# A change to a kernel

A Trainium2 kernel in raw Bass. Each change is traced through the code before it is run; then its result is given, and at the end why.

## The kernel

This version passes the check below. Parts that the changes do not touch are left out, as marked.

~~~python
import concourse.bass as bass
from concourse import mybir
from contextlib import ExitStack
def build_gnn(nc, x, src, dst, src_dense, dst_dense, edge_pairs, edge_last, W1, b1, g1, be1, W2, b2, Wu, bu, gn, bn, M1, c1, M2, c2, out):
    f32, bf16, f16, i32 = mybir.dt.float32, mybir.dt.bfloat16, mybir.dt.float16, mybir.dt.int32
    ALU = mybir.AluOpType
    ACT = mybir.ActivationFunctionType
    X = mybir.AxisListType.X
    XY = mybir.AxisListType.XY
    EPS = 1e-5
    N, F = x.shape
    ED = edge_last.shape[1]
    BLOCKS, BC = src.shape[1], src.shape[2]
    EB = 128 * BC
    UN = 5
    ROUNDS = BLOCKS // UN
    WIN = 64
    WINDOWS = -(-N // WIN)
    H = M1.shape[1]
    HS = H // 128
    TP = max(t for t in range(1, 129) if N % t == 0)
    T = N // TP
    Q = 4
    CH = 20 if T % 20 == 0 else Q
    CHUNKS = T // CH
    BQ = CH // Q
    PAIRS = -(-BC // 2)
    DENSE, GC = src_dense.shape[1], src_dense.shape[2]
    GP = -(-GC // 2)
    PW = 12
    GW = 128
    BANKS = -(-BLOCKS // 512)
# ... lines 33 to 39 stand in the diff
        def sb(name, shape, dt=f32):
            return ctx.enter_context(nc.sbuf_tensor(name, shape, dt))
        def region(name, size):
            left = [sb(name, [128, size // 4]), 0]
            def view(shape, dt=f32):
                count = 1
                for n in shape[1:]:
                    count *= n
                words = (count * (2 if dt in (bf16, f16) else 4) + 3) // 4
                part = left[0][0:shape[0], left[1]:left[1] + words]
                left[1] += words
                assert left[1] <= size // 4, (name, left[1] * 4, size)
                if dt != f32:
                    part = part.bitcast(dt)[:, 0:count]
                if len(shape) > 2:
                    names = "abcd"[:len(shape) - 1]
# ... lines 56 to 69 stand in the diff
        base_int = sb("base_int", [1, BLOCKS], i32)
        flag = sb("flag", [1, 1], i32)
        worst = sb("worst", [128, 8])
        worst_row = sb("worst_row", [1, 1])
        number_i = sb("number_i", [128, 1], i32)
        number = sb("number", [128, 1])
        keys_all = sb("keys_all", [128, DENSE + 1, 2 * GC], f16)
        keys = sb("keys", [128, 2 * GC])
        held_all = sb("held_all", [128, DENSE])
        at_int = sb("at_int", [1, DENSE, GP], i32)
# ... lines 80 to 85 left out
        m1 = sb("m1", [F, H])
        m2 = sb("m2", [128, HS, F])
        gcol = sb("gcol", [128, 2])
        c1col = sb("c1col", [128, HS])
        rows = sb("rows", [1, 5, F])
        b2rep = sb("b2rep", [3, BC, F], bf16)
        ones_b = sb("ones_b", [3, 128], bf16)
        gb = sb("gb", [128, 2, F])
        ones = sb("ones", [1, 128])
        ident = sb("ident", [128, 128])
        winf = sb("winf", [128, BC, WIN], bf16)
        keyf = sb("keyf", [128, PW * T], f16)
        lowf = sb("lowf", [128, TP], f16)
        wbase = sb("wbase", [128, 1])
        reln = sb("reln", [128, BC])
        dst_n = sb("dst_n", [128, BC], i32)
        stat = sb("stat", [TP, 4, CH])
        idx = sb("idx", [128, UN, BC], i32)
# ... lines 104 to 125 stand in the diff
        dst_all = view([128, BLOCKS, BC], i32)
        src_d = view([128, DENSE, GC], i32)
        dst_d = view([128, DENSE, GC], i32)
        base_row = view([1, BLOCKS])
        pair_row = view([1, DENSE, GP])
        base_all = view([128, BLOCKS])
        b2part = view([1, 3, F], bf16)
        b2left = view([1, 2, F])
        offs = view([128, DENSE, GP])
        again()
        key_f = view([128, DENSE, GC])
        low_f = view([128, DENSE, GC])
        again()
        ea = view([2 * ED, UN, PAIRS * 128])
        zb = view([128, UN, BC, F])
        zn = view([128, 2, 2 * PAIRS, F])
        sq = view([128, 2, BC, F])
        hT = view([128, UN, PAIRS * 128])
        msg = view([128, UN, BC, F])
        again()
        hparts = view([TP, T, 3, F], bf16)
        ps = ctx.enter_context(nc.psum_tensor("ps", [128, 8, 512], f32))
        zp, tp, mp, ag = ([ps[:, 2 * k + i, :] for i in range(2)] for k in range(4))
# ... lines 149 to 154 stand in the diff
        def per_tile(a, n):
            return a.unsqueeze(1).broadcast_to([a.shape[0], n, a.shape[1]])
        NORM = 15
        def wait(eng, semaphore, value):
            if not isinstance(value, int) or value > 0:
                eng.wait_ge(semaphore, value)
        def repeated(eng, count, body):
            body(0)
            with eng.Fori(1, count) as g:
                body(g)
# ... lines 165 to 197 left out
        s_dstep = sem("setup_vector_steps")
# ... lines 199 to 215 left out
        with nc.Block() as block:
            @block.sync
            def _(sp):
# ... lines 219 to 244 left out
                def chunk(g):
                    wait(sp, s_prc, BQ * g + BQ)
                    sp.dma_start(ptab_t[:, bass.ds(g * CH, CH), :], prow[:, :, :]).then_inc(s_ps, 16)
# ... lines 248 to 251 left out
            def _(pool):
                pool.iota(iot[:, :], [[1, 128]], base=0, channel_multiplier=-1).then_inc(s_iota, 1)
                pool.iota(wint[:, :, :], [[0, BC], [1, WIN]], base=0, channel_multiplier=0).then_inc(s_iota, 1)
                pool.iota(number_i[:, :], [[0, 1]], base=0, channel_multiplier=1).then_inc(s_iota, 1)
                pool.iota(key_i[:, :], [[1, max(PW * T, TP)]], base=0, channel_multiplier=0).then_inc(s_iota, 1)
                def chunk(g):
                    for q in range(BQ):
                        wait(pool, s_cp, BQ * g + q + 1)
                        pool.tensor_copy(cT[:, bass.ds(g * (CH * TP) + q * Q * TP, Q * TP)],
                                         cols[:, q % 2, :]).then_inc(s_cT, 1)
                repeated(pool, CHUNKS, chunk)
            @block.vector
            def _(v):
# ... lines 265 to 294 left out
                def chunk(g):
                    xg = xs[:, bass.ds(g * CH, CH), :]
                    v.tensor_reduce(stat[:, 0, :], xg, X, ALU.add).then_inc(s_norm, 1)
                    wait(v, s_norm, NORM * g + 1)
                    v.tensor_scalar(stat[:, 1, :], stat[:, 0, :], 1.0 / F, None, ALU.mult).then_inc(s_norm, 1)
                    wait(v, s_norm, NORM * g + 2)
                    wait(v, s_pad, g)
                    v.tensor_tensor(xc[:, :, :], xg, bcast(stat[:, 1, :], F), ALU.subtract).then_inc(s_cen, 1)
                    wait(v, s_sqd, g + 1)
                    v.tensor_reduce(stat[:, 2, :], sqc[:, :, :], X, ALU.add).then_inc(s_norm, 1)
                    wait(v, s_norm, NORM * g + 3)
                    rstd(v, stat[:, 2, :], stat[:, 3, :], stat[:, 0, :], s_norm, NORM * g + 3)
                    wait(v, s_cen, 2 * g + 1)
                    v.tensor_tensor(xc[:, :, :], xc[:, :, :], bcast(stat[:, 3, :], F), ALU.mult).then_inc(s_cen, 1)
# ... lines 309 to 313 left out
                for k in range(BANKS):
                    lo, n = 512 * k, min(512, BLOCKS - 512 * k)
# ... lines 316 to 321 left out
                for k in range(GBANKS):
                    lo, hi = k * PER, min((k + 1) * PER, DENSE)
# ... lines 324 to 347 left out
                v.tensor_scalar(low_f[:, :, :], src_d[:, :, :], 1.0 / TP, -(TP - 1) / 2 / TP,
                                ALU.mult, ALU.add).then_inc(s_dstep, 1)
                v.wait_ge(s_dstep, nb + 15)
                v.tensor_scalar(low_f[:, :, :], low_f[:, :, :], float(3 << 22), float(3 << 22),
                                ALU.add, ALU.subtract).then_inc(s_dstep, 1)
                v.wait_ge(s_dstep, nb + 16)
                v.scalar_tensor_tensor(key_f[:, :, :], key_f[:, :, :], float(T), low_f[:, :, :],
                                       ALU.mult, ALU.add).then_inc(s_dstep, 1)
                v.wait_ge(s_dstep, nb + 17)
                v.scalar_tensor_tensor(low_f[:, :, :], low_f[:, :, :], float(-TP), src_d[:, :, :],
                                       ALU.mult, ALU.add).then_inc(s_dstep, 1)
                v.wait_ge(s_dstep, nb + 18)
                v.tensor_copy(keys_all[:, 0:DENSE, 0:GC], key_f[:, :, :]).then_inc(s_fin, 1)
                v.tensor_copy(keys_all[:, 0:DENSE, GC:2 * GC], low_f[:, :, :]).then_inc(s_fin, 1)
                v.memset(keys_all[:, DENSE, :], 0.0).then_inc(s_fin, 1)
                v.tensor_scalar(at_int[:, :, :], offs[0:1, :, :], float(T), None, ALU.mult).then_inc(s_dstep, 1)
# ... lines 364 to 366 left out
                v.tensor_scalar(held_all[:, :], offs[:, :, GP - 1], number[:, 0:1], float(PW),
                                ALU.subtract, ALU.add).then_inc(s_dstep, 1)
                v.wait_ge(s_dstep, nb + 21)
                v.tensor_scalar(held_all[:, :], held_all[:, :], 0.0, None, ALU.is_gt).then_inc(s_dstep, 1)
                v.tensor_reduce(worst_row[:, :], zp[0][0:1, 0:128], X, ALU.max).then_inc(s_dstep, 1)
                v.wait_ge(s_dstep, nb + 23)
                v.tensor_scalar(flag[:, :], worst_row[:, :], 0.0, None, ALU.is_gt).then_inc(s_dstep, 1)
                v.wait_ge(s_bp, BANKS + 1)
                v.tensor_copy(gb[:, :, :], zp[1][:, 0:2 * F].rearrange("p (k f) -> p k f", k=2)).then_inc(s_dstep, 1)
            @block.scalar
            def _(a):
                a.wait_ge(s_const, 10)
                def chunk(g):
                    wait(a, s_cen, 2 * g + 1)
                    a.activation(sqc[:, :, :], xc[:, :, :], ACT.Square).then_inc(s_sqd, 1)
                    wait(a, s_cen, 2 * g + 2)
                    wait(a, s_padfree, g + 1)
                    a.activation(hpad[:, :, F:2 * F], xc[:, :, :], ACT.Relu).then_inc(s_pad, 1)
                    for q in range(BQ):
                        wait(a, s_tr, BQ * g + q + 1)
                        wait(a, s_cT, BQ * g + max(q - 1, 0))
                        a.activation(cols[:, q % 2, :], tp[q % 2][:, 0:Q * TP], ACT.Copy).then_inc(s_cp, 1)
                        wait(a, s_pr, BQ * g + q + 1)
                        if q == 0:
                            wait(a, s_ps, 16 * g)
                        a.activation(prow[:, q * Q:(q + 1) * Q, :],
                                     mp[q % 2][0:TP, 0:Q * F].rearrange("p (t f) -> p t f", t=Q),
                                     ACT.Copy).then_inc(s_prc, 1)
                repeated(a, CHUNKS, chunk)
            @block.tensor
            def _(pe):
# ... lines 398 to 400 left out
                def chunk(g):
                    wait(pe, s_pad, g + 1)
                    for q in range(BQ):
                        for t in range(Q):
                            mm = pe.transpose(tp[q % 2][:, t * TP:(t + 1) * TP], hpad[:, q * Q + t, :],
                                              ident[0:TP, 0:TP])
                        mm.then_inc(s_tr, 1)
                        wait(pe, s_cp, BQ * g + q + 1)
                        for t in range(Q):
                            o = mp[q % 2][0:TP, t * F:(t + 1) * F]
                            pe.matmul(o, ones[:, 0:TP], b1r[:, :], start=True, stop=False)
                            mm = pe.matmul(o, cols[F:2 * F, q % 2, t * TP:(t + 1) * TP],
                                           w1n[F:2 * F, :], start=False, stop=True)
                        mm.then_inc(s_pr, 1)
                        wait(pe, s_prc, BQ * g + q + 1)
                    pe.sem_inc(s_padfree, 1)
                repeated(pe, CHUNKS, chunk)
                pe.wait_ge(s_dstep, 15)
                for k in range(BANKS):
                    lo, n = 512 * k, min(512, BLOCKS - 512 * k)
                    pe.matmul(ag[k][:, 0:n], ones[:, :], base_row[:, lo:lo + n], start=True, stop=True).then_inc(s_bp, 1)
                for k in range(GBANKS):
                    lo, hi = k * PER, min((k + 1) * PER, DENSE)
                    pe.matmul(mp[k][:, 0:(hi - lo) * GP], ones[:, :],
                              pair_row[:, lo:hi, :].rearrange("o s q -> o (s q)"), start=True, stop=True).then_inc(s_g, 1)
                pe.matmul(zp[1][:, 0:2 * F], ones[:, :], rows[:, 2:4, :].rearrange("o k f -> o (k f)"),
                          start=True, stop=True).then_inc(s_bp, 1)
                pe.wait_ge(s_dstep, 16 + BANKS + 3 * GBANKS + 14)
                pe.transpose(zp[0][0:1, 0:128], worst[:, 6:7], ident[:, :]).then_inc(s_wt, 1)
        def gather(pool, table, n, j, done):
            for c in range(BC):
                pool.indirect_dma_start(
                    out=gat[:, j, c, :], out_offset=None, in_=table[:, :],
                    in_offset=bass.IndirectOffsetOnAxis(ap=idx[:, j, c:c + 1], axis=0)).then_inc(done, 16)
        def edge_products(pe, j):
            for k in range(PAIRS):
                two = 2 * k + 1 < BC
                mm = pe.matmul(zp[j % 2][:, 2 * k * F:(2 * k + 1 + two) * F],
                               ea[0:(1 + two) * ED, j, k * 128:(k + 1) * 128],
                               w1e[0:(1 + two) * ED, 0:(1 + two) * F], start=True, stop=True)
            return mm
        def transposes(pe, j):
            for k in range(PAIRS):
                mm = pe.transpose(tp[j % 2][:, k * 128:(k + 1) * 128],
                                  zn[:, j % 2, 2 * k:2 * k + 2, :].rearrange("p c f -> p (c f)"), ident[:, :])
            return mm
        def second_products(pe, j):
# ... lines 448 to 450 left out
            for k in range(BC // 2):
                mm = pe.matmul(o[:, k * 128:(k + 1) * 128], hT[:, j, k * 128:(k + 1) * 128], w2d[:, :],
                               start=False, stop=(k == PAIRS - 1), skip_group_check=True)
            if BC % 2:
                k = BC // 2
                mm = pe.matmul(o[:, k * 128:k * 128 + F], hT[0:F, j, k * 128:(k + 1) * 128],
                               w2d[0:F, 0:F], start=False, stop=True, skip_group_check=True)
            return mm
        def window_sums(pe, j, rows_of, to=ag):
            for c in range(BC):
                mm = pe.matmul(to[j % 2][0:F, 0:WIN], rows_of[:, c, :], oh[:, j, c, :],
# ... lines 462 to 474 left out
        def add_sums(v, n, j, of=ag):
            b = v.value_load(base_int[0:1, bass.ds(n, 1)], min_val=0, max_val=N)
            to = cT[0:F, bass.ds(b, WIN)]
# ... lines 478 to 512 left out
        with nc.Block() as block:
            @block.sync
            def _(sp):
                def step(r, j):
                    n = r * UN + j
                    wait(sp, g_ep, n - UN + 1)
                    load_edges(sp, n, j, g_ea[j])
                with sp.If(flagged(sp) == 0):
                    rounds(sp, step, 0)
            @block.gpsimd
            def _(pool):
                def step(r, j):
                    n = r * UN + j
                    wait(pool, g_idx, n + 1)
                    wait(pool, g_z, n - UN + 1)
                    wait_alone(pool, "gpsimd")
                    gather(pool, ptab, n, j, g_gat[j])
                with pool.If(flagged(pool) == 0):
                    rounds(pool, step, 0)
# ... lines 532 to 561 left out
            def _(a):
                def step(r, j):
# ... lines 564 to 571 left out
                    if there(n):
                        wait(a, g_t, n + 1)
                        wait(a, g_m, n + 1 - UN)
                        a.activation(hT[:, s, :], tp[s % 2][:, 0:PAIRS * 128], ACT.Silu,
                                     bias=gcol[:, 1:2], scale=gcol[:, 0:1]).then_inc(g_h, 1)
# ... lines 577 to 638 left out
        def general(layer, table):
# ... lines 640 to 657 left out
            def scalar(a):
                with a.Fori(0, BLOCKS) as n:
                    a.wait_ge(x_done, n + 1)
                    indices(a, n, 0).then_inc(x_idx, 1)
                    if layer == 0:
# ... lines 663 to 665 left out
                        a.activation(hT[:, 0, :], tp[0][:, 0:PAIRS * 128], ACT.Silu,
                                     bias=gcol[:, 1:2], scale=gcol[:, 0:1]).then_inc(x_h, 1)
# ... lines 668 to 689 left out
            def vector(v):
# ... lines 691 to 693 left out
                with v.Fori(0, BLOCKS) as n:
# ... lines 695 to 707 left out
                    with v.Fori(0, WINDOWS) as w:
# ... lines 709 to 717 left out
                        to = cT[0:F, bass.ds(w * WIN, WIN)]
# ... lines 719 to 724 left out
                def _(sp):
                    with sp.If(flagged(sp) != 0):
                        sync(sp)
                @block.gpsimd
                def _(pool):
                    with pool.If(flagged(pool) != 0):
                        gpsimd(pool)
                @block.tensor
                def _(pe):
                    with pe.If(flagged(pe) != 0):
                        tensor(pe)
                @block.scalar
                def _(a):
                    with a.If(flagged(a) != 0):
                        scalar(a)
                @block.vector
                def _(v):
                    with v.If(flagged(v) != 0):
                        vector(v)
# ... lines 744 to 749 left out
        u_q = sem("update_squared")
        u_h = sem("layer1_h_ready")
        u_hi = sem("h_high_part")
# ... lines 753 to 759 stand in the diff
            @block.gpsimd
            def _(pool):
                def chunk(g):
                    for q in range(BQ):
                        wait(pool, u_u, BQ * g + max(q - 1, 0))
                        pool.tensor_copy(cols[:, q % 2, :],
                                         cT[:, bass.ds(g * (CH * TP) + q * Q * TP, Q * TP)]).then_inc(u_w, 1)
                repeated(pool, CHUNKS, chunk)
            @block.tensor
            def _(pe):
                def chunk(g):
                    for q in range(BQ):
                        wait(pe, u_w, BQ * g + q + 1)
                        wait(pe, u_s, BQ * g + max(q - 1, 0))
                        for t in range(Q):
                            o = mp[q % 2][0:TP, t * F:(t + 1) * F]
                            pe.matmul(o, ones[:, 0:TP], rows[:, 1, :], start=True, stop=False)
                            mm = pe.matmul(o, cols[:, q % 2, t * TP:(t + 1) * TP], wu[:, :],
                                           start=False, stop=True)
                        mm.then_inc(u_u, 1)
                    wait(pe, u_h, g + 1)
                    for q in range(BQ):
                        wait(pe, u_cp, BQ * g + max(q - 1, 0))
                        wait_alone(pe, "tensor")
                        for t in range(Q):
                            mm = pe.transpose(tp[q % 2][0:F, t * TP:(t + 1) * TP], prow[:, q * Q + t, :],
# ... lines 786 to 789 left out
            def _(a):
                def chunk(g):
# ... lines 792 to 805 left out
                    a.activation(prow[:, :, :], xc[:, :, :], ACT.Relu).then_inc(u_h, 1)
                    part = hparts[:, bass.ds(g * CH, CH), :, :]
                    wait(a, u_h, g + 1)
                    a.activation(part[:, :, 0, :], prow[:, :, :], ACT.Copy).then_inc(u_hi, 1)
                    wait(a, u_left, g + 1)
                    a.activation(part[:, :, 1, :], sqc[:, :, :], ACT.Copy).then_inc(u_mid, 1)
                    for q in range(BQ):
                        wait(a, u_t, BQ * g + q + 1)
                        a.activation(cT[0:F, bass.ds(g * (CH * TP) + q * Q * TP, Q * TP)],
                                     tp[q % 2][0:F, 0:Q * TP], ACT.Copy).then_inc(u_cp, 1)
                repeated(a, CHUNKS, chunk)
            @block.vector
            def _(v):
                def norm(base, g, k):
                    v.tensor_reduce(stat[:, 0, :], xc[:, :, :], X, ALU.add).then_inc(u_v, 1)
# ... lines 821 to 824 left out
                    v.wait_ge(u_q, 2 * g + k + 1)
                    v.tensor_reduce(stat[:, 2, :], sqc[:, :, :], X, ALU.add).then_inc(u_v, 1)
                    v.wait_ge(u_v, base + 3)
# ... lines 828 to 834 stand in the diff
                    wait(v, u_v, g * (2 * NORM + 2) + NORM + 1)
                    v.tensor_tensor(xc[:, :, :], xc[:, :, :], per_tile(gb[0:TP, 0, :], CH), ALU.mult).then_inc(u_x, 1)
                    wait(v, u_x, 4 * g + 1)
                    v.tensor_tensor(xc[:, :, :], xc[:, :, :], per_tile(gb[0:TP, 1, :], CH), ALU.add).then_inc(u_x, 1)
                    wait(v, u_x, 4 * g + 2)
                    xg = xs[:, bass.ds(g * CH, CH), :]
                    v.tensor_tensor(xc[:, :, :], xg, xc[:, :, :], ALU.add).then_inc(u_x, 1)
                    wait(v, u_x, 4 * g + 3)
                    v.tensor_scalar(xg, xc[:, :, :], 1.0, None, ALU.mult).then_inc(u_x, 1)
                    wait(v, u_x, 4 * g + 4)
                    norm(g * (2 * NORM + 2) + NORM + 1, g, 1)
                    part = hparts[:, bass.ds(g * CH, CH), :, :]
# ... lines 847 to 851 left out
                repeated(v, CHUNKS, chunk)
            @block.sync
            def _(sp):
# ... lines 855 to 862 stand in the diff
        k_sum = sem("l1_window_summed")
        k_add = sem("l1_sums_added")
        d_zero = sem("counts_zeroed")
# ... lines 866 to 868 left out
        d_use = sem("columns_multiplied")
        d_first = sem("pair_first_node_added")
        d_copy = sem("pair_nodes_copied")
        d_sum = sem("group_summed")
        d_raw = sem("group_sums_copied")
        d_turn = sem("group_sums_turned")
        d_add = sem("group_sums_added")
# ... lines 876 to 883 stand in the diff
            return t[:, d, :] if isinstance(d, int) else t[:, bass.ds(d, 1), :].rearrange("p o c -> p (o c)")
        with nc.Block() as block:
            @block.gpsimd
            def _(pool):
                def step(r, j):
                    n = r * UN + j
                    wait(pool, k_idx, n + 1)
                    wait(pool, k_sum, n - UN + 1)
                    wait_alone(pool, "gpsimd")
                    gather(pool, htab, n, j, k_gat[j])
                def both(r):
                    for j in range(UN):
                        step(r, j)
                with pool.If(flagged(pool) == 0):
                    repeated(pool, G0, both)
            @block.scalar
            def _(a):
                def index(r, j):
# ... lines 902 to 929 stand in the diff
                    n = r * UN + j
# ... lines 931 to 1008 stand in the diff
                        v.tensor_scalar(ohk[:, c % OHS, :], keyf[:, :], keys[:, c:c + 1], None, ALU.is_equal)\
                         .then_inc(d_half, 1)
# ... lines 1011 to 1044 stand in the diff
        with nc.Block() as block:
            @block.tensor
            def _(pe):
                def batch(b):
                    wait(pe, e_r, HS * b)
                    for h in range(HS):
                        pe.matmul(tp[h][:, 0:Q * TP], m1[:, h * 128:(h + 1) * 128],
                                  cT[0:F, bass.ds(b * (Q * TP), Q * TP)], start=True, stop=True).then_inc(e_h, 1)
                    wait(pe, e_r, HS * b + HS)
                    wait(pe, e_x, b)
                    for t in range(Q):
                        o = mp[0][0:TP, t * F:(t + 1) * F]
                        pe.matmul(o, ones[:, 0:TP], rows[:, 4, :], start=True, stop=False)
                        for h in range(HS):
                            mm = pe.matmul(o, hid[:, h, t * TP:(t + 1) * TP], m2[:, h, :],
                                           start=False, stop=(h == HS - 1))
                    mm.then_inc(e_o, 1)
                repeated(pe, BATCHES, batch)
            @block.scalar
            def _(a):
                def batch(b):
                    for h in range(HS):
                        wait(a, e_h, HS * b + h + 1)
                        wait(a, e_o, b)
                        a.activation(hid[:, h, :], tp[h][:, 0:Q * TP], ACT.Relu, bias=c1col[:, h:h + 1]).then_inc(e_r, 1)
                repeated(a, BATCHES, batch)
            @block.vector
# ... lines 1072 to 1081 stand in the diff
                    wait(sp, e_x, b + 1)
                    sp.dma_start(out_t[:, bass.ds(b * Q, Q), :], xs[:, bass.ds(b * Q, Q), :]).then_inc(e_st, 16)
                repeated(sp, BATCHES, batch)
                sp.wait_ge(e_st, 16 * BATCHES)
BLOCK_COLUMNS = 5
INPUTS = ["x", "src", "dst", "src_dense", "dst_dense", "edge_pairs", "edge_last", "L0_gnn_W1", "L0_gnn_b1", "L0_gnn_g1", "L0_gnn_be1", "L0_gnn_W2", "L0_gnn_b2",
          "L0_gnn_Wu", "L0_gnn_bu", "L0_gnn_gn", "L0_gnn_bn", "L1_gnn_W1", "L1_gnn_b1", "L1_gnn_W2", "L1_gnn_b2"]
def kernel(x, src, dst, edge_attr_32, **weights):
    import numpy as np
    import concourse.bacc as bacc
    from concourse.bass_utils import run_bass_kernel_spmd
    E, ED = edge_attr_32.shape
    edges = 128 * BLOCK_COLUMNS
    blocks = E // edges
    rounds, columns = blocks // 5, 5 * BLOCK_COLUMNS
# ... lines 1097 to 1116 left out
~~~

## The check

Each version is built for the chip and then run in the instruction-level simulator with its race detector on. The run must end, and the outputs must be finite and agree with the reference within bounds. A version can fail by a data race, a semaphore race, a deadlock, NaN or inf, wrong values, a read of memory that it has not written, or a refusal by the build. The simulator fills memory that was never written with NaN and refuses most reads of bytes that still belong to an earlier tile. The race detector takes semaphore waits and drains, with what follows from them, as order. Queue order serves between TensorE's matmuls and transposes, except in the row-tile case below; on another engine it does not order a compute instruction's write after an earlier compute instruction's read, whatever the distance. It also counts as data races, when nothing orders them, two engines on one PSUM bank and 32-partition quadrant, reads included; two matmuls from different row tiles of one tiling mode into one bank and quadrant; and two Pool instructions in which different Q7 cores both read or both write the same 16 partitions, the cores being counted from each operand's start partition. A wait on an engine's compute instruction covers its earlier compute instructions. Most reads of SBUF or PSUM bytes last written under another tensor's name are refused, padding included.

## Change 1, to the kernel above

~~~diff
--- before.py
+++ after.py
@@ -33,7 +33,7 @@
     PER = 512 // GP
     GBANKS = -(-DENSE // PER)
     G0 = ROUNDS - DENSE
-    assert GC == UN * BC and G0 == DENSE + 1 and 4 * T <= 512 and PW == 12
+    assert GC == UN * BC and G0 == DENSE + 1 and 4 * T <= 512 and PW == 12 and DENSE % 2 == 0
     assert BC % 2 == 1 and BLOCKS % UN == 0 and T % CH == 0 and CH % Q == 0 and F == 64 and ED == 32 and TP * Q <= 512
     ctx = ExitStack()
     with ctx:
@@ -56,14 +56,14 @@
                     part = part.rearrange(f"p ({' '.join(names)}) -> p {' '.join(names)}",
                                           **{k: n for k, n in zip(names[:-1], shape[1:-1])})
                 return part
-            def again():
-                left[1] = 0
+            def again(keep=0):
+                left[1] = keep // 4
             return view, again
         def sem(name):
             return ctx.enter_context(nc.semaphore(name))
         ptab = nc.dram_tensor("layer0_rows", (N, F), f32, kind="Internal").ap()
         htab = nc.dram_tensor("layer1_rows", (N, F), f32, kind="Internal").ap()
-        xs = sb("xs", [TP, T, F])
+        xtab = nc.dram_tensor("residual_rows", (N, F), f32, kind="Internal").ap()
         cT = sb("cT", [128, N + GW])
         src_all = sb("src_all", [128, BLOCKS, BC], i32)
         rel_all = sb("rel_all", [128, BLOCKS, BC], bf16)
@@ -104,22 +104,25 @@
         gat = sb("gat", [128, UN, BC, F])
         oh = sb("oh", [128, UN, BC, WIN])
         st = sb("st", [128, UN, 3, BC])
-        view, again = region("node_buffers", 42048)
+        OHS = 4
+        XB = T * F * 4
+        view, again = region("node_buffers", max(XB + 5 * CH * F * 4 + 2 * Q * TP * 4,
+                                                 2 * (GW + PW) * T * 2 + 3 * F * 4 + OHS * (PW * T + 128) * 2))
+        xs = view([TP, T, F])
         xc = view([TP, CH, F])
         sqc = view([TP, CH, F])
         prow = view([TP, CH, F])
         cols = view([128, 2, Q * TP])
         hpad = view([TP, CH, 2 * F])
-        again()
+        again(XB)
         key_i = view([128, max(PW * T, TP)], i32)
         wint = view([128, BC, WIN], i32)
         iot = view([128, 128], i32)
-        again()
+        again(XB)
         hid = view([128, HS, Q * TP])
         again()
-        OHS = 5
         raw = view([128, 3 * F])
-        cnt = view([TP, (GW + PW) * T], bf16)
+        cnt = view([TP, 2, (GW + PW) * T], bf16)
         ohk = view([128, OHS, PW * T], bf16)
         ohl = view([128, OHS, 128], bf16)
         view, again = region("edge_buffers", max(3 * F * T * 2, 38400))
@@ -149,6 +152,7 @@
         x_t = x.rearrange("(t p) f -> p t f", p=TP)
         out_t = out.rearrange("(t p) f -> p t f", p=TP)
         ptab_t = ptab.rearrange("(t p) f -> p t f", p=TP)
+        xtab_t = xtab.rearrange("(t p) f -> p t f", p=TP)
         htab_t = htab.rearrange("(t p) f -> p t f", p=TP)
         def bcast(a, n):
             return a.unsqueeze(2).broadcast_to([a.shape[0], a.shape[1], n])
@@ -753,7 +757,9 @@
         u_left = sem("h_rest")
         u_mid = sem("h_middle_part")
         u_low = sem("h_low_part")
+        u_x = sem("residual_steps")
         u_st = sem("layer1_rows_stored")
+        u_xst = sem("residual_stored")
         u_t = sem("layer1_transposed")
         u_cp = sem("layer1_columns_copied")
         with nc.Block() as block:
@@ -828,7 +834,6 @@
                     rstd(v, stat[:, 2, :], stat[:, 3, :], stat[:, 0, :], u_v, base + 3)
                     v.wait_ge(u_c, 2 * g + k + 1)
                     v.tensor_tensor(xc[:, :, :], xc[:, :, :], bcast(stat[:, 3, :], F), ALU.mult).then_inc(u_v, 1)
-                u_x = sem("residual_steps")
                 def chunk(g):
                     wait(v, u_s, BQ * g + BQ)
                     norm(g * (2 * NORM + 2), g, 0)
@@ -855,8 +860,11 @@
                 def chunk(g):
                     wait(sp, u_h, g + 1)
                     sp.dma_start(htab_t[:, bass.ds(g * CH, CH), :], prow[:, :, :]).then_inc(u_st, 16)
+                    wait(sp, u_x, 4 * g + 4)
+                    sp.dma_start(xtab_t[:, bass.ds(g * CH, CH), :], xs[:, bass.ds(g * CH, CH), :]).then_inc(u_xst, 16)
                 repeated(sp, CHUNKS, chunk)
                 sp.wait_ge(u_st, 16 * CHUNKS)
+                sp.wait_ge(u_xst, 16 * CHUNKS)
         k_idx = sem("l1_index_ready")
         k_gat = [sem(f"l1_rows_gathered{j}") for j in range(UN)]
         k_oh = sem("l1_one_hot_ready")
@@ -876,8 +884,14 @@
         WT = PW // 3 * T
         built = [ps[:TP, 3 * k:3 * k + 3, 0:WT] for k in range(2)]
         wide = ps[:, 6, 0:3 * F]
-        turned = ps[0:F, 6, 3 * F:3 * F + GW]
+        turned = ps[0:F, 7, 128:128 + GW]
         agl = [ps[:, 7, :]] * 2
+        PARTS = 10
+        def two(body):
+            def both(e):
+                body(2 * e, 0)
+                body(2 * e + 1, 1)
+            return both
         def columns_back(c):
             return OHS if c >= OHS else c + GC - max(k for k in range(GC) if k % OHS == c)
         def group_of(t, d):
@@ -902,28 +916,33 @@
                     n = r * UN + j
                     wait(a, k_sum, n - UN + 1)
                     indices(a, n, j).then_inc(k_idx, 1)
-                def both(d):
-                    for q in range(GP):
-                        wait(a, d_use, d * GC + min(2 * q + 2, GC))
-                        if q == 0:
-                            wait(a, d_sum, d)
-                        wait(a, d_copy, (d * GP + q) * 2)
-                        at = a.value_load(group_of(at_int, d)[:, q:q + 1], min_val=0, max_val=GW * T)
-                        a.activation(cnt[:, bass.ds(at + WT, 2 * WT)].rearrange("p (b k) -> p b k", b=2),
-                                     built[q % 2][:, 1:3, :], ACT.Copy).then_inc(d_copy, 1)
-                        wait(a, d_first, d * GP + q + 1)
-                        a.activation(cnt[:, bass.ds(at + T, WT - T)], built[q % 2][:, 0, T:WT], ACT.Copy).then_inc(d_copy, 1)
-                        if q % 2 == 1 and q < 2 * UN:
-                            index(d + 1, q // 2)
+                def raw_sums(d):
                     wait(a, d_sum, d + 1)
                     wait(a, d_turn, d)
                     held = held_all[:, d:d + 1] if isinstance(d, int) else held_all[:, bass.ds(d, 1)]
                     a.activation(raw[:, :], wide, ACT.Copy, scale=held).then_inc(d_raw, 1)
+                def both(d, s):
+                    for q in range(GP):
+                        wait(a, d_use, d * GC + min(2 * q + 2, GC))
+                        if q == 0:
+                            wait(a, d_sum, d - 1)
+                        pair = built[(s * GP + q) % 2]
+                        wait(a, d_copy, (d * GP + q) * 2)
+                        at = a.value_load(group_of(at_int, d)[:, q:q + 1], min_val=0, max_val=GW * T)
+                        a.activation(cnt[:, s, bass.ds(at + WT, 2 * WT)].rearrange("p (b k) -> p b k", b=2),
+                                     pair[:, 1:3, :], ACT.Copy).then_inc(d_copy, 1)
+                        wait(a, d_first, d * GP + q + 1)
+                        a.activation(cnt[:, s, bass.ds(at + T, WT - T)], pair[:, 0, T:WT], ACT.Copy).then_inc(d_copy, 1)
+                        if q % 2 == 1 and q < 2 * UN:
+                            index(d + 1, q // 2)
+                        if q == GP - 2 and not (isinstance(d, int) and d == 0):
+                            raw_sums(d - 1)
                 with a.If(flagged(a) == 0):
                     for j in range(UN):
                         index(0, j)
                     a.wait_ge(d_zero, 1)
-                    repeated(a, DENSE, both)
+                    repeated(a, DENSE // 2, two(both))
+                    raw_sums(DENSE - 1)
             @block.tensor
             def _(pe):
                 def sums(r, j):
@@ -931,78 +950,86 @@
                     wait(pe, k_gat[j], r * (16 * BC) + 16 * BC)
                     wait(pe, k_oh, n + 1)
                     wait(pe, k_add, n)
+                    if j == 0:
+                        wait(pe, d_add, r - 1)
                     window_sums(pe, j, gat[:, j, :, :], agl).then_inc(k_sum, 1)
+                def product(d, s, lo, hi):
+                    if lo == 0:
+                        wait(pe, d_first, d * GP + GP)
+                        wait(pe, d_copy, (d * GP + GP) * 2)
+                        wait(pe, d_raw, d)
+                    for t in range(lo, hi):
+                        mm = pe.matmul(wide, cnt[:, s, t:t + (GW - 1) * T + 1:T],
+                                       hparts[:, t, :, :].rearrange("p k f -> p (k f)"), start=(t == 0), stop=(t == T - 1))
+                    if hi == T:
+                        mm.then_inc(d_sum, 1)
                 def turn(d):
                     wait(pe, d_raw, d + 1)
+                    wait(pe, k_add, (d + 2) * UN)
                     wait(pe, d_add, d)
                     for k in range(3):
                         mm = pe.matmul(turned, raw[:, k * F:(k + 1) * F], ident[:, :], start=(k == 0), stop=(k == 2))
                     mm.then_inc(d_turn, 1)
-                def both(d):
+                def both(d, s):
                     for q in range(GP):
-                        back = 2 if q > 1 else 1 if q == 0 else 3
-                        wait(pe, d_first, d * GP + q + 1 - back)
-                        wait(pe, d_copy, (d * GP + q + 1 - back) * 2)
+                        wait(pe, d_first, d * GP + q - 1)
+                        wait(pe, d_copy, (d * GP + q - 1) * 2)
                         for c in range(2 * q, min(2 * q + 2, GC)):
                             wait(pe, d_key, d * GC + c + 1)
                             for b in range(3):
-                                mm = pe.matmul(built[q % 2][:, b, :], ohl[:, c % OHS, 0:TP],
+                                mm = pe.matmul(built[(s * GP + q) % 2][:, b, :], ohl[:, c % OHS, 0:TP],
                                                ohk[:, c % OHS, b * WT:(b + 1) * WT],
                                                start=(c == 2 * q), stop=(c == min(2 * q + 1, GC - 1)))
                             mm.then_inc(d_use, 1)
                         if q % 2 == 1 and q < 2 * UN:
                             sums(d, q // 2)
-                        if q == 2 and not (isinstance(d, int) and d == 0):
-                            turn(d - 1)
-                    wait(pe, d_first, d * GP + GP)
-                    wait(pe, d_copy, (d * GP + GP) * 2)
-                    wait(pe, d_raw, d)
-                    wait(pe, d_add, d)
-                    for t in range(T):
-                        mm = pe.matmul(wide, cnt[:, t:t + (GW - 1) * T + 1:T],
-                                       hparts[:, t, :, :].rearrange("p k f -> p (k f)"), start=(t == 0), stop=(t == T - 1))
-                    mm.then_inc(d_sum, 1)
+                        if not (isinstance(d, int) and d == 0):
+                            if 1 <= q <= PARTS:
+                                product(d - 1, 1 - s, (q - 1) * T // PARTS, q * T // PARTS)
+                            if q == GP - 1:
+                                turn(d - 1)
                 with pe.If(flagged(pe) == 0):
-                    repeated(pe, DENSE, both)
-                    turn(DENSE - 1)
+                    repeated(pe, DENSE // 2, two(both))
+                    product(DENSE - 1, 1, 0, T)
                     for j in range(UN):
                         sums(DENSE, j)
+                    turn(DENSE - 1)
             @block.vector
             def _(v):
                 def one_hots(r, j):
                     n = r * UN + j
                     wait(v, k_sum, n + 1 - UN)
                     one_hot(v, j, block_of(rel_all, n)).then_inc(k_oh, 1)
-                def add_block(r, j, groups):
+                def add_block(r, j):
                     n = r * UN + j
                     wait(v, k_sum, n + 1)
                     wait(v, k_add, n)
-                    wait(v, d_add, groups)
+                    wait(v, d_add, r - 1)
                     add_sums(v, n, j, agl).then_inc(k_add, 1)
-                def add_group(d, blocks):
+                def add_group(d):
                     base = v.value_load(base_int[0:1, bass.ds((d + G0) * UN, 1)], min_val=0, max_val=N)
                     wait(v, d_turn, d + 1)
-                    wait(v, k_add, blocks)
+                    wait(v, k_add, (d + 2) * UN)
                     wait(v, d_add, d)
                     to = cT[0:F, bass.ds(base, GW)]
                     v.tensor_tensor(to, to, turned, ALU.add).then_inc(d_add, 1)
-                def add_first(d, q):
+                def add_first(d, s, q):
                     y = d * GP + q
                     if q == 0:
                         wait(v, d_use, d * GC + 2)
-                        wait(v, d_sum, d)
-                        v.tensor_copy(cnt[:, 0:T], built[0][:, 0, 0:T]).then_inc(d_first, 1)
+                        wait(v, d_sum, d - 1)
+                        v.tensor_copy(cnt[:, s, 0:T], built[s * GP % 2][:, 0, 0:T]).then_inc(d_first, 1)
                         return
                     at = v.value_load(group_of(at_int, d)[:, q:q + 1], min_val=0, max_val=GW * T)
                     wait(v, d_use, d * GC + min(2 * q + 2, GC))
                     wait(v, d_copy, y * 2)
                     wait(v, d_first, y)
-                    to = cnt[:, bass.ds(at, T)]
-                    v.tensor_tensor(to, to, built[q % 2][:, 0, 0:T], ALU.add).then_inc(d_first, 1)
+                    to = cnt[:, s, bass.ds(at, T)]
+                    v.tensor_tensor(to, to, built[(s * GP + q) % 2][:, 0, 0:T], ALU.add).then_inc(d_first, 1)
                 def load_keys(d):
                     wait_alone(v, "vector")
                     v.tensor_copy(keys[:, :], group_of(keys_all, d)).then_inc(d_load, 1)
-                def both(d):
+                def both(d, s):
                     wait(v, d_load, d + 1)
                     for c in range(GC):
                         wait(v, d_use, d * GC + c + 1 - columns_back(c))
@@ -1011,34 +1038,38 @@
                         v.tensor_scalar(ohl[:, c % OHS, 0:TP], lowf[:, :], keys[:, GC + c:GC + c + 1], None, ALU.is_equal)\
                          .then_inc(d_key, 1)
                         if c % 2 == 1 and c > 1:
-                            add_first(d, c // 2 - 1)
+                            add_first(d, s, c // 2 - 1)
+                        if c == 1 and not (isinstance(d, int) and d == 0):
+                            add_first(d - 1, 1 - s, GP - 1)
+                        if c == 2 and not (isinstance(d, int) and d <= 1):
+                            add_group(d - 2)
                         if c % 4 == 2 and c // 4 < UN - 1:
                             one_hots(d, c // 4 + 1)
                         if c % 4 == 2 and c >= 6:
-                            add_block(d, c // 4 - 1, d - (c < 12))
-                        if c == 12 and not (isinstance(d, int) and d == 0):
-                            add_group(d - 1, d * UN + 2)
+                            add_block(d, c // 4 - 1)
                     wait(v, d_key, d * GC + GC)
                     load_keys(d + 1)
-                    add_first(d, GP - 2)
-                    add_first(d, GP - 1)
+                    add_first(d, s, GP - 2)
                     one_hots(d + 1, 0)
                 with v.If(flagged(v) == 0):
-                    v.memset(cnt[:, :], 0.0).then_inc(d_zero, 1)
+                    v.memset(cnt[:, :, :], 0.0).then_inc(d_zero, 1)
                     v.wait_ge(s_fin, 3)
                     load_keys(0)
                     v.wait_ge(d_zero, 1)
                     one_hots(0, 0)
-                    repeated(v, DENSE, both)
-                    add_group(DENSE - 1, DENSE * UN)
+                    repeated(v, DENSE // 2, two(both))
+                    add_first(DENSE - 1, 1, GP - 1)
+                    add_group(DENSE - 2)
                     for j in range(UN):
                         if j:
                             one_hots(DENSE, j)
-                        add_block(DENSE, j, DENSE)
+                        add_block(DENSE, j)
+                    add_group(DENSE - 1)
         general(1, htab)
         e_h = sem("mlp_hidden_products")
         e_r = sem("mlp_hidden_ready")
         e_o = sem("mlp_products")
+        e_ld = sem("residual_loaded")
         e_x = sem("result_ready")
         e_st = sem("result_stored")
         BATCHES = T // Q
@@ -1072,10 +1103,16 @@
             def _(v):
                 def batch(b):
                     wait(v, e_o, b + 1)
+                    wait(v, e_ld, 16 * b + 16)
                     xb = xs[:, bass.ds(b * Q, Q), :]
                     v.tensor_tensor(xb, xb, mp[0][0:TP, 0:Q * F].rearrange("p (t f) -> p t f", t=Q),
                                     ALU.add).then_inc(e_x, 1)
                 repeated(v, BATCHES, batch)
+            @block.gpsimd
+            def _(pool):
+                def load(b):
+                    pool.dma_start(xs[:, bass.ds(b * Q, Q), :], xtab_t[:, bass.ds(b * Q, Q), :]).then_inc(e_ld, 16)
+                repeated(pool, BATCHES, load)
             @block.sync
             def _(sp):
                 def batch(b):
~~~

### Trace

1. Hunks in order:
   - assert gains `DENSE % 2 == 0`.
   - `again(keep)`; new DRAM tensor `xtab`; `xs` becomes a view of `node_buffers`, with later views restarted at `XB`.
   - `OHS` 5 to 4; `cnt` gets two halves.
   - `u_x` moves out, `u_xst` is new, SP stores `xs` to `xtab`.
   - `turned` moves from bank 6 to bank 7, columns 128:256; `PARTS`, `two`.
   - ScalarE: `raw_sums` one group late. TensorE: `product` in ten parts, `turn` later. VectorE: `add_first`, `add_group`, `add_block` shifted.
   - MLP: new `e_ld`, Pool loads `xs` batch by batch, VectorE waits for it.

2. Space. Take T = 80 and TP = 125 as an example (N itself is not printed): XB = 80·64·4 = 20480. The first layout is 20480 + 25600 + 4000 = 50080. The second is 768 + 44800 + 4·(960+128)·2 = 54272. The region is the maximum, 54272, which replaces 42048 plus the separate `xs` of 20480, so the total shrinks. `raw`, `cnt`, `ohk`, `ohl` add to 54272 exactly. The `key_i`, `wint`, `iot` and `hid` views start beyond `xs`, so x survives until the update.

3. Is `xs` saved before `cnt` overwrites it? The fourth `u_x` increment of chunk g is the `tensor_scalar(xg, ...)`. SP waits `u_x` 4g+4, stores, and ends on `u_xst` 16·CHUNKS inside that block. `norm(..., 1)` afterwards works on `xc` only. `cnt` is written in a later block. All views belong to one tensor name. This closes.

4. One-hot slots with OHS = 4, GC = 25. `columns_back`: c=0 gives 0+25−24 = 1; c=1 gives 26−21 = 5; c=2 and 3 give 5; then 4. Group d, c=1 waits `d_use` 25d−3, which is column 21 of the previous group, the last user of slot 1. Correct.

5. `built` slots. Pair y = 13d+q; d = 2e+s makes y%2 equal (13s+q)%2. TensorE waits `d_first` y−1 and `d_copy` 2(y−1), so pair y−2 is drained. For y=0 the values are negative and skipped. For y=13, built[1], the wait is 12, pairs 0 to 11, which includes pair 11 in built[1]. VectorE reads bank 0 of the three while ScalarE reads banks 1 and 2; ScalarE reads bank 0 only after `d_first` y+1. No bank is shared at once.

6. `cnt` halves. `add_first(d, s, 0)` and ScalarE's q=0 wait `d_sum` d−1, so product d−2, the last reader of the same half, is done. `product(d−1)` starts at q=1 after `d_first` 13d and `d_copy` 26d. VectorE supplies `add_first(d−1, GP−1)` at c=1. Parts are 0..8, 8..16, ..., 72..80; the last increments `d_sum` at q=10. Only t=0 has start, and bank 6 receives nothing else, so interleaved groups in other banks do not clear its bits.

7. Could the new order deadlock? A middle group d:
   - PE q=10 finishes the product. ScalarE q=11 runs `raw_sums(d−1)`, waiting `d_sum` d and `d_turn` d−1; turn d−2 was in the previous group.
   - PE q=12 turns d−1, waiting `d_raw` d, `k_add` 5(d+1) and `d_add` d−1. `add_block(d, 4)` is at c=22, and its sum is PE q=9, columns 18 and 19. Key c=22 needs `d_use` 19 within the group. Met.
   - VectorE in group d+1, c=2 adds group d−1 after turn d−1. PE at q=1 of d+1 waits `d_add` d for j=0, with columns 2 and 3 needed first; key 3 follows `add_group` without a need of that sum. Met.
   - `add_first(d, 10)` at c=23 needs `d_use` 22, PE q=10, which needs only `d_first` through pair 8. Met.

8. First and last trips. d=0 skips the product and turn; d=1 is still an int, so `add_group` is skipped. After the loop: product of DENSE−1, sums of round DENSE after `d_add` DENSE−1, then turn after `k_add` 5(DENSE+1). VectorE issues `add_first` for the last pair, `add_group(DENSE−2)`, the five blocks, then the last group. ScalarE issues `raw_sums(DENSE−1)`. These match without a cycle.

9. Bank 7 now holds `agl` at columns 0:64 and `turned` at 128:256. Does a start clear live sums, or does a read collide? `turn(d)` waits for all block adds through round d+1, so no sums are pending and VectorE has read them. The next sums, j=0, wait for `d_add` r−1, so `turned` has been read. `cT` adds alternate through `k_add` (d+2)·5 and `d_add` r−1. Closes.

10. MLP residual load. Pool runs `pool.dma_start(xs[:, bass.ds(b * Q, Q), :], ...).then_inc(e_ld, 16)` for all BATCHES = 20 with no wait between them. VectorE does `wait(v, e_ld, 16 * b + 16)` before reading batch b. Source bytes are ordered by step 3, the slices are disjoint, and a DMA from Pool between DRAM and SBUF is legal.

11. Does count 16 mean batch 0 landed? Each load posts 16 single increments from engines that finish independently. With loads 0 and 1 in flight, 15 from load 0 and one from load 1 make 16. The Trainium skill, DMA: Bandwidth & Descriptors, states that two DMAs in flight sharing one semaphore let such a wait pass before the earlier DMA has fully landed, and that DMAs through one engine are not ordered. For b=1, 32 can be met with load 2's increments; only b=19, value 320, is unambiguous.

12. Does anything limit loads in flight? Pool waits on neither `e_x` nor `e_ld`; nothing else closes this. By contrast, `e_st`, `u_st` and `u_xst` are waited on in SP for their totals, and the layer gathers use `k_gat[j]`, one semaphore per slot, reused only after `k_sum`. The new wait is therefore unlike those. If it passes early, VectorE reads `xs` while the DMA is writing it.

13. The reordered group pipeline closes on banks, halves and counts. The open place is `e_ld`, whose intermediate waits can be met by increments of different, unordered loads. It is a semaphore race in kind, with the data race on `xs` as its consequence, and it exists on every run. The remaining doubt is whether the detector takes loads on one Pool queue as ordered. The forecast is a report of a semaphore race at the residual load.

Verdict before the run: it fails with a semaphore race (chance of passing: 30 in 100).

### Result

The version failed with a semaphore race.

~~~text
SemaphoreRace: DVE (I-10324) waits for semaphore $228 residual_loaded >= 16, which can be met by Pool (I-10351) (incremented it to 16) and also by Pool (I-10369) (incremented it to 176): on hardware the wait may pass after either.
~~~

## Trying a fix

Step 11 found this fault. The message's DVE wait for residual_loaded >= 16 is VectorE's `e_ld` wait at b = 0; 16 and 176 are the counts after Pool's loads 0 and 10. A wait for the total, 16 * BATCHES, leaves no uncounted load.

~~~diff
--- before.py
+++ after.py
@@ -1104,5 +1104,5 @@
                 def batch(b):
                     wait(v, e_o, b + 1)
-                    wait(v, e_ld, 16 * b + 16)
+                    wait(v, e_ld, 16 * BATCHES)
                     xb = xs[:, bass.ds(b * Q, Q), :]
                     v.tensor_tensor(xb, xb, mp[0][0:TP, 0:Q * F].rearrange("p (t f) -> p t f", t=Q),
~~~

Pool issues exactly BATCHES loads with 16 each and waits on nothing of VectorE, so the total is always reached and every load has landed before `xs` is read. No space or semaphore is added. The repeated wait stays met in later batches. The remaining risk is a second fault in the reordered group pipeline that this message hid; recounting its banks, halves and counts shows none. Chance of passing: 88 in 100.

The patched version passed the check.

The run confirms that the total wait removes the race, and that the space layout and reordered group pipeline pass with it; the patched version was not run on a chip. The patch cures the fault but adds more order than needed: VectorE's first add now waits for the last load, which gives up overlap between later loads and earlier adds. The total replaces the one wait on `e_ld`, so no other printed wait on it needs mending.

## Why change 1 failed

The deciding rule is on the Trainium skill's DMA page: a Pool DMA posts one increment from each of 16 engines that finish independently, so with several loads in flight on one semaphore an intermediate count does not say which load has landed.

A chip could be harmed: VectorE could add to `xs` bytes not yet loaded, which can still hold `raw` or `cnt` data, and the load could then overwrite the sum. The kernel before change 1 had no such load, because `xs` was a tensor of its own and stayed resident.

The trace in hindsight. The forecast was right, and steps 10 to 12 decided it and hold. Steps 2, 6, 10 and 11 use assumed sizes, since N is not printed, but the race does not depend on them. The result settles step 13's doubt: being issued on one Pool queue does not order the completions of the loads. The patched version leaves the regrouped `cnt`, `built` and bank 7 pipeline as change 1 wrote it, so its pass agrees with steps 4 to 9, although no run tested those hunks alone.

To carry over. When a change streams data in by several DMAs that share one semaphore, check that every DMA which an intermediate wait does not count is ordered after that wait or after the increments that the wait counts, or that each in-flight slot has its own semaphore; otherwise wait only for the total.
